# A change to a kernel

A Trainium2 kernel in raw Bass. Each change is traced through the code before it is run; then its result is given, and at the end why.

## The inputs

From the reference program:

~~~python
kernel_name = 'mk_metaformer_d2_conv_nhwc384_r4_db607d'
~~~

The reference program's inputs, by name, type and shape:

~~~text
x: float32 [16, 16, 16, 96]
L0_conv_qkv_w: float32 [288, 96]
L0_conv_qkv_b: float32 [288]
L0_conv_proj_w: float32 [96, 96]
L0_conv_proj_b: float32 [96]
L0_conv_logit_scale: float32 [12, 1, 1]
L0_conv_cpb_w1: float32 [128, 2]
L0_conv_cpb_b1: float32 [128]
L0_conv_cpb_w2: float32 [12, 128]
L0_ffn_W1: float32 [384, 96]
L0_ffn_b1: float32 [384]
L0_ffn_W2: float32 [96, 384]
L0_ffn_b2: float32 [96]
L1_conv_w_q: float32 [96, 96]
L1_conv_b_q: float32 [96]
L1_conv_w_off0: float32 [3, 3, 16, 96]
L1_conv_b_off0: float32 [96]
L1_conv_ln_g: float32 [96]
L1_conv_ln_b: float32 [96]
L1_conv_w_offp: float32 [16, 2]
L1_conv_w_k: float32 [96, 96]
L1_conv_b_k: float32 [96]
L1_conv_w_v: float32 [96, 96]
L1_conv_b_v: float32 [96]
L1_conv_w_o: float32 [96, 96]
L1_conv_b_o: float32 [96]
L1_ffn_gate_w: float32 [96, 4]
L1_ffn_gate_b: float32 [4]
L1_ffn_w1: float32 [4, 96, 384]
L1_ffn_b1: float32 [4, 384]
L1_ffn_w2: float32 [4, 384, 96]
L1_ffn_b2: float32 [4, 96]
~~~

## The kernel

This version passes the check below. Parts that the changes do not touch are left out, as marked.

~~~python
from contextlib import ExitStack
import concourse.bass as bass
from concourse import mybir
F32 = mybir.dt.float32
BF16 = mybir.dt.bfloat16
ALU = mybir.AluOpType
ACT = mybir.ActivationFunctionType
AX = mybir.AxisListType
RMAX = bass.bass_isa.ReduceOp.max
P = 128
IMAGES = 16
SIDE = 16
TOK = SIDE * SIDE
TILES = TOK // P
C = 96
HEADS = 12
HD = C // HEADS
PAIRS = HEADS // 2
SLOT = 64
SPLIT = 6 * HD
MASKROWS = 5
MAXCOL = SPLIT + MASKROWS
# ... lines 23 to 28 left out
QIMG = GROUPS * GIMG
EPSQ = 1e-5
QB = 128.0
LIM = QB - EPSQ
DG = 6
GC = C // DG
EXPERTS = 4
REL = 15 * 15
SHIFT = 4
# ... lines 38 to 45 stand in the diff
        def sb(name, shape, dt=F32):
            return ctx.enter_context(nc.sbuf_tensor(name, shape, dt))
        ident = sb("ident", [P, P])
        identb = sb("identb", [P, P], BF16)
        perm_in = sb("perm_in", [P, P])
        perm_out = sb("perm_out", [P, P])
        flip = sb("flip", [WIN, P])
        mask_q = sb("mask_q", [P, TILES, MASKROWS])
        mask_k = sb("mask_k", [P, TILES, MASKROWS])
# ... lines 55 to 113 left out
        norms = {h: dict(stats=sb(h + "stats", [P, TILES, 6]), mv=sb(h + "mv", [P, TILES, 2]),
                         veps=sb(h + "veps", [P, TILES]), rstd=sb(h + "rstd", [P, TILES])) for h in "ps"}
        f_xn = sb("f_xn", [P, TILES, C])
        b_xn = sb("b_xn", [P, TILES, C])
        f_xnt = sb("f_xnt", [C + 1, TOK])
        b_xnt = sb("b_xnt", [C + 1, TOK])
        xst = sb("xst", [C + 1, TOK])
        sq = sb("sq", [P, TILES, 2, HEADS, HD])
        ss = sb("ss", [P, TILES, 2 * HEADS])
        rn = sb("rn", [P, TILES, 2, HEADS])
        qk = sb("qk", [P, 2, TILES, HEADS, HD])
# ... lines 125 to 130 stand in the diff
        nm = sb("nm", [P, TILES, 2, PAIRS])
        nmr = sb("nmr", [P, TILES, 2, PAIRS])
        prob = sb("prob", [P, 4, 2, TOK])
        ot = sb("ot", [P, 3, TOK])
        rec = sb("rec", [P, TILES, HEADS])
        on = sb("on", [P, TILES, C])
        ont = sb("ont", [C + 1, TOK])
        hb = sb("hb", [P, 3, MT, TOK])
        ycl = sb("ycl", [C, TOK])
        qpad = sb("qpad", [C, 3, SIDE + 2, SIDE])
        tn = sb("tn", [P, TILES, C])
        tnt = sb("tnt", [C, TOK])
        th = sb("th", [C, 2, TOK])
        hat = sb("hat", [C, 2, TOK])
        hatx = sb("hatx", [P, TILES, DG, SIDE])
# ... lines 146 to 154 left out
        ps = ctx.enter_context(nc.psum_tensor("ps", [P, 8, 512], F32))
# ... lines 156 to 162 left out
        xn_dram = nc.dram_tensor("xn_scratch", [TOK, C], F32).ap()
        bt_dram = nc.dram_tensor("bt_scratch", [HEADS, REL], F32).ap()
# ... lines 165 to 171 left out
        def signals(prefix, owner, **counts):
            for k, n in counts.items():
                made[prefix + k] = (Signal(prefix + k, n), owner)
# ... lines 175 to 178 left out
        bias_dma = plain_sem("bias_dma")
        setup_dve = plain_sem("setup_dve")
        setup_pool = plain_sem("setup_pool")
        setup_pe = plain_sem("setup_pe")
        setup_act = plain_sem("setup_act")
        gam = [plain_sem(f"gamma{n}") for n in range(2)]
        gam_all = [plain_sem(f"gamma_all{n}") for n in range(2)]
        gam_ready = [plain_sem(f"gamma_ready{n}") for n in range(2)]
        own_sems = {k: plain_sem(k) for k in ("dve_first", "dve_mid", "dve_last", "dve_sample", "pool_split")}
# ... lines 188 to 194 stand in the diff
        signals("b_", "dve", cl=3, gm=3)
        signals("b_", "act", h=3, y2_sb=3)
        signals("b_", "pe", y2=3)
# ... lines 198 to 205 stand in the diff
        def S(name):
            return made[name][0].sem
        def waits(eng, prefix, i):
            def w(name, k):
                sig = made[prefix + name][0]
                eng.wait_ge(sig.sem, sig.at(i, k))
            return w
        def prime(eng, who):
# ... lines 214 to 216 left out
        settled = {k: plain_sem("settled_" + k) for k in ("sp", "pool", "pe")}
        def settle(eng, who):
            eng.sem_inc(settled[who], 1)
# ... lines 220 to 225 left out
        def run_pass(eng, order, **parts):
            depth = len(parts)
            for j in range(1, depth):
                turn_of(order, {c: p(j - n) for n, (c, p) in enumerate(parts.items()) if j > n})
            with eng.Fori(depth, IMAGES + 1) as j:
                turn_of(order, {c: p(j - n) for n, (c, p) in enumerate(parts.items())})
            for j in range(IMAGES + 1, IMAGES + depth):
                turn_of(order, {c: p(j - n) for n, (c, p) in enumerate(parts.items()) if j - n <= IMAGES})
# ... lines 234 to 236 left out
        class Own:
            def __init__(self, eng, sem):
                self.eng, self.sem, self.n = eng, own_sems[sem], 0
                eng.sem_clear(self.sem)
            def mark(self, ins):
                ins.then_inc(self.sem, 1)
                self.n += 1
                return self.n
            def wait(self, n):
                self.eng.wait_ge(self.sem, n)
            def link(self, ins):
                self.wait(self.mark(ins))
# ... lines 249 to 252 left out
        def _(sp):
            prime(sp, "sp")
            for t, name in loads:
                sp.dma_start(t[:], A[name]).then_inc(weights_in, 16)
            sp.wait_ge(setup_act, 2)
            sp.dma_start(bt_dram, bt_sb[:, :]).then_inc(bt_dma, 16)
            sp.wait_ge(bt_dma, 16)
            for rj in range(8):
                for cj in range(8):
                    src = bt_dram.rearrange("h (r c) -> h r c", c=15)[:, rj:rj + 8, cj:cj + 8]
                    sp.dma_start(ebraw[rj * 8 + cj:rj * 8 + cj + 1, :, :], src).then_inc(bt_dma, 16)
            sp.wait_ge(setup_dve, DSETUP)
            for k in range(3):
                for t in range(TILES):
                    sp.dma_start(bias3[k:k + 1, :, t, :], bpart[:, k, 0:EXPERTS * C].rearrange("p (h n) -> p h n", h=2)).then_inc(bias_dma, 16)
                sp.dma_start(cbias3[k:k + 1, :], bpart[:, k, EXPERTS * C:]).then_inc(bias_dma, 16)
# ... lines 269 to 271 left out
                return ((bass.ds(base + SHIFT * SIDE, P), 0, slice(0, P)),
                        (bass.ds(base + SHIFT * SIDE + P, cut), 1, slice(0, cut)),
                        (bass.ds(base, P - cut), 1, slice(cut, P)))
            def project_a(i):
                w = waits(sp, "a_", i)
                w("xn", 0)
                settle(sp, "sp")
                for rows_, t, part in shifted(i):
# ... lines 280 to 285 stand in the diff
            def finish_a(i):
                w = waits(sp, "a_", i)
                yield
                yield
                w("x1", 1)
                settle(sp, "sp")
                for rows_, t, part in shifted(i):
# ... lines 293 to 299 stand in the diff
                w = waits(sp, "c_", i)
                base = (i - 1) * TOK
                w("xadd", 0)
                settle(sp, "sp")
                sp.dma_start(xraw[:, :, :], x1_dram[bass.ds(base, TOK), :].rearrange("(t p) c -> p t c", p=P)).then_inc(S("c_x_in"), 16)
                yield
                yield
                w("rows_in", 0)
                settle(sp, "sp")
                w("xn", 1)
                settle(sp, "sp")
                sp.dma_start(xn_dram.rearrange("(t p) c -> p t c", p=P), f_xn[:, :, :]).then_inc(S("c_xn_out"), 16)
                for _ in range(ORDER_C.count("o") - 3):
                    yield
                w("t3", 0)
                settle(sp, "sp")
                w("xn_out", 16)
                settle(sp, "sp")
                for g in range(DG):
                    src = xn_dram.rearrange("(r c) (g k) -> r c g k", c=SIDE, g=DG)[:, :, g, :]
                    sp.dma_start(rows[GC * g:GC * g + SIDE, g, :, :], src).then_inc(S("c_rows_in"), 16)
                yield
            def sample_c(i):
                for _ in range(ORDER_C.count("s")):
                    yield
            def attend_c(i):
                for _ in range(ORDER_C.count("a")):
                    yield
            def experts_c(i):
                w = waits(sp, "c_", i)
                base = (i - 1) * TOK
                for _ in range(ORDER_C.count("e") - 1):
                    yield
                w("acc", 2)
                settle(sp, "sp")
                sp.dma_start(out[bass.ds(base, TOK), :].rearrange("(t p) c -> p t c", p=P), acc[:, :, :]).then_inc(S("c_out"), 16)
                yield
            run_pass(sp, ORDER_C, o=offsets_c, s=sample_c, a=attend_c, e=experts_c)
            sp.wait_ge(S("c_out"), (IMAGES + 1) * 16)
        @block.gpsimd
        def _(pool):
# ... lines 341 to 346 left out
            setup(g.memset(stack[:], 0.0))
            setup(g.memset(va[:], 0.0))
            setup(g.memset(rows[:], 0.0))
            setup(g.memset(qpad[:], 0.0))
# ... lines 351 to 353 left out
            pool.wait_ge(setup_pool, 8)
            for t in range(TILES):
                for a, m in ((0, mask_q), (1, mask_k)):
                    setup(g.tensor_copy(stack[:, a, t, :, SPLIT:MAXCOL],
                                        m[:, t:t + 1, :].to_broadcast([P, HEADS, MASKROWS])))
            setup(g.memset(stack[:, 1, :, :, MAXCOL:FULL].rearrange("p t h c -> p (t h) c"), 1.0))
            setup(g.memset(va[:, :, :, HD:HD + 1], 1.0))
            pool.wait_ge(setup_pool, 14)
# ... lines 362 to 404 stand in the diff
                w = waits(pool, "a_", i)
                for _ in range(2):
                    yield
                w("var2", 1)
# ... lines 409 to 415 stand in the diff
            g.partition_all_reduce(ggall[:, 1], gg[:, 1], P, RMAX).then_inc(gam_all[1], 1)
            g.memset(stack[:, :, :, :, SPLIT:MAXCOL], 0.0).then_inc(setup_pool, 1)
            pool.wait_ge(setup_pool, 15)
            def offsets_c(i):
                w = waits(pool, "c_", i)
                yield
                w("var", 1)
                power("p", "c_rstd")
                for _ in range(4):
                    yield
                w("cvar", 1)
                power("p", "c_crstd")
                for _ in range(5):
                    yield
# ... lines 430 to 445 stand in the diff
                w = waits(pool, "c_", i)
                yield
                w("var3", 1)
                power("s", "c_rstd3")
                for _ in range(12):
                    yield
            run_pass(pool, ORDER_C, o=offsets_c, s=sample_c, a=attend_c, e=experts_c)
        @block.vector
        def _(dve):
# ... lines 455 to 467 left out
            setup(v.memset(ont[C:C + 1, :], 1.0))
# ... lines 469 to 480 left out
            for g in range(GROUPS):
                v.tensor_scalar(w1s[:, g1 * g:g1 * (g + 1)], w1[:, g1 * g:g1 * (g + 1)], wmean[0:C, 0, g:g + 1], None, ALU.subtract).then_inc(setup_dve, 1)
                v.tensor_scalar(w2s[:, :, gw * g:gw * (g + 1)], w2[:, :, gw * g:gw * (g + 1)], wmean[:, 1, g:g + 1], None, ALU.subtract).then_inc(setup_dve, 1)
            n[0] += 2 * GROUPS
            setup(v.tensor_copy(bpart[:, 0, :], be2[:]))
            setup(v.tensor_tensor(bres[:], be2[:], bpart[:, 0, :], ALU.subtract))
            setup(v.tensor_copy(bpart[:, 1, :], bres[:]))
            setup(v.tensor_tensor(bpart[:, 2, :], bres[:], bpart[:, 1, :], ALU.subtract))
# ... lines 489 to 493 left out
            def norm(half, own, srcs, eps, ready):
                n = norms[half]
                for t in range(TILES):
                    own.mark(v.bn_stats(n["stats"][:, t, :], srcs[t]))
                own.wait(own.n)
                for t in range(TILES):
                    own.mark(v.bn_aggr(n["mv"][:, t, :], n["stats"][:, t, :]))
                own.wait(own.n)
                v.tensor_scalar(n["veps"][:], n["mv"][:, :, 1], eps, None, ALU.add).then_inc(S(ready), 1)
            def normed(half, dst, srcs):
                n = norms[half]
                for t in range(TILES):
                    ins = v.tensor_scalar(dst[:, t, :], srcs[t], n["mv"][:, t, 0:1], n["rstd"][:, t:t + 1], ALU.subtract, ALU.mult)
# ... lines 507 to 509 left out
            def negmax_parts(own, ts):
                part = lambda k: stack[:, 0, ts, :, MAXCOL + k].rearrange("p t (b a) -> p t a b", a=2)
                own.link(v.tensor_copy(part(0), nm[:, ts]))
                own.link(v.tensor_tensor(nmr[:, ts], nm[:, ts], part(0), ALU.subtract))
                own.link(v.tensor_copy(part(1), nmr[:, ts]))
                return v.tensor_tensor(part(2), nmr[:, ts], part(1), ALU.subtract)
            def divide(own, t, bank):
                o = ps[:, bank, 0:384].rearrange("p (h c) -> p h c", c=32)
                own.link(v.reciprocal(rec[:, t, :], o[:, :, HD]))
                return v.tensor_tensor(on[:, t].rearrange("p (h c) -> p h c", c=HD), o[:, :, 0:HD],
                                       rec[:, t, :].to_broadcast([P, HEADS, HD]), ALU.mult)
            dve.wait_ge(setup_act, ASETUP)
            def project_a(i):
                w = waits(dve, "a_", i)
                own = Own(dve, "dve_first")
                w("x_in", 48)
                v.tensor_copy(kept(i), xin[:])
                norm("p", own, both(xin), 1e-6, "a_var")
                yield
                w("rstd", 1)
                normed("p", f_xn, both(xin)).then_inc(S("a_xn"), 1)
                yield
                w("sq", 2)
# ... lines 533 to 546 stand in the diff
                w = waits(dve, "a_", i)
                own = Own(dve, "dve_mid")
                yield
                for t in range(TILES):
                    w("s", t + 1)
                    own.link(v.tensor_reduce(nm[:, t], ps[:, 2 + 2 * t:4 + 2 * t, 0:PAIRS * WIN].rearrange("p a (b n) -> p a b n", n=WIN),
                                             AX.X, ALU.max, negate=True))
                    negmax_parts(own, slice(t, t + 1)).then_inc(S("a_nm"), 1)
                yield
                yield
                for t in range(TILES):
                    w("exp", t + 1)
# ... lines 559 to 562 left out
            def finish_a(i):
                w = waits(dve, "a_", i)
                own = Own(dve, "dve_last")
# ... lines 566 to 571 left out
                w("proj", 1)
                v.tensor_tensor(xres[:], kept(i), tiles(7, C), ALU.add).then_inc(S("a_x1"), 1)
                w("x1", 1)
                norm("s", own, both(xres), 1e-5, "a_var2")
                yield
                w("rstd2", 1)
                normed("s", b_xn, both(xres)).then_inc(S("a_xn2"), 1)
                yield
                w("y1_sb", 1)
# ... lines 581 to 587 stand in the diff
                dve.wait_ge(gam_all[n], 1)
                own.link(v.tensor_scalar(gs[:, n], ggall[:, n], EPSQ, None, ALU.add))
                own.link(v.reciprocal(gs[:, n], gs[:, n]))
                own.link(v.tensor_scalar(gs[:, n], gs[:, n], QB, None, ALU.mult))
                own.link(v.memset(qs[:], 0.0))
                v.tensor_copy(qs[:, 0:QIMG].rearrange("p (g n) -> p g n", n=GIMG),
                              gs[:, n].to_broadcast([P, GROUPS, GIMG])).then_inc(gam_ready[n], 1)
                dve.wait_ge(gam_ready[n], 1)
            dve.wait_ge(S("a_gm"), IMAGES + 1)
            gammas(0, gm1, qs1)
            with dve.Fori(1, GROUPS + 1) as i:
                own = Own(dve, "dve_first")
                w = waits(dve, "b_", i)
                for u in range(GIMG):
# ... lines 602 to 605 left out
                    own.link(v.tensor_scalar(h0, y1all[:, img].rearrange("p a m n -> p (a m n)"), qs1[:, img], LIM, ALU.mult, ALU.min))
# ... lines 607 to 614 left out
            def offsets_c(i):
                w = waits(dve, "c_", i)
                own = Own(dve, "dve_first")
                own.link(v.tensor_scalar(ycl[:], y2all[:, bass.ds(i - 1, 1), :].rearrange("p a n -> p (a n)"),
# ... lines 619 to 628 left out
                w("rstd", 1)
# ... lines 630 to 637 left out
                w("crstd", 1)
                own.link(normed("p", tn, both(tiles(0, C))))
                row = lambda x: x[:, :].rearrange("p (a c) -> p a c", a=1).to_broadcast([P, TILES, C])
                own.link(v.tensor_tensor(tn[:], tn[:], row(lng), ALU.mult))
# ... lines 642 to 646 left out
                w("tanh", 1)
                flat = lambda x: x[:].rearrange("p a n -> p (a n)")
                own.link(v.scalar_tensor_tensor(flat(th), flat(th), SIDE / 2.0, flat(posc), ALU.mult, ALU.add))
                own.link(v.scalar_tensor_tensor(flat(hat), flat(th), -1.0, flat(th), ALU.mult, ALU.min))
                v.tensor_scalar(flat(hat), flat(hat), 1.0, 0.0, ALU.add, ALU.max).then_inc(S("c_hat"), 1)
                yield
            def sample_c(i):
                w = waits(dve, "c_", i)
                own = Own(dve, "dve_sample")
                for k in range(6):
                    t, b = k // 3, k % 3
                    if k == 0:
                        w("hatx", 1)
                    w("t3", k + 1)
                    hx = hatx[:, t, 2 * b:2 * b + 2, :].rearrange("p g c -> p (g c)")
# ... lines 662 to 668 left out
                    else:
                        own.link(ins)
# ... lines 671 to 674 left out
            def attend_c(i):
                w = waits(dve, "c_", i)
                own = Own(dve, "dve_mid")
# ... lines 678 to 696 left out
            def experts_c(i):
                w = waits(dve, "c_", i)
                own = Own(dve, "dve_last")
# ... lines 700 to 706 left out
                w("rstd3", 1)
                normed("s", b_xn, both(xres)).then_inc(S("c_xn3"), 1)
                yield
                w("gate", 1)
                own.link(v.tensor_copy(sc[:], tiles(7, EXPERTS)))
                own.link(v.tensor_reduce(scm[:], sc[:], AX.X, ALU.max))
                v.tensor_tensor(sc[:], sc[:], scm[:].to_broadcast([P, TILES, EXPERTS]), ALU.subtract).then_inc(S("c_gsub"), 1)
                yield
                w("gexp", 1)
# ... lines 716 to 721 stand in the diff
                    own.mark(v.tensor_tensor(gt[:, t], other, mine, ALU.is_gt))
                    own.mark(v.tensor_tensor(eq[:, t], other, mine, ALU.is_equal))
                own.wait(own.n)
                for t in range(TILES):
# ... lines 726 to 740 stand in the diff
                    w("y", half + 1)
                    for e in range(2):
                        src = acc if half or e else xres
                        for t in range(TILES):
                            ins = v.scalar_tensor_tensor(acc[:, t, :], tiles(7, 2 * C)[:, t, C * e:C * e + C],
                                                         sc[:, t, 2 * half + e:2 * half + e + 1], src[:, t, :], ALU.mult, ALU.add)
                            if e == 0:
                                own.mark(ins)
                        if e == 0:
                            own.wait(own.n)
                    ins.then_inc(S("c_acc"), 1)
                    if half == 0:
                        w("acc", 1)
                        for _ in range(4):
                            yield
                yield
            run_pass(dve, ORDER_C, o=offsets_c, s=sample_c, a=attend_c, e=experts_c)
        @block.scalar
        def _(act):
# ... lines 760 to 768 left out
            act.wait_ge(setup_pe, 4)
            setup(a.copy(bt_sb[:], ps[0:HEADS, 2, 0:REL]))
            act.wait_ge(setup_pe, 5)
            setup(a.activation(ebz[:, 0:6], ps[:, 3, 0:384].rearrange("p (h n) -> p h n", n=WIN), ACT.Tanh, scale=0.5))
            setup(a.activation(ebz[:, 6:12], ps[:, 4, 0:384].rearrange("p (h n) -> p h n", n=WIN), ACT.Tanh, scale=0.5))
            act.wait_ge(setup_dve, DSETUP)
            setup(a.activation(expbias[:], ebz[:].rearrange("p (b a) n -> p a b n", a=2), ACT.Exp))
            setup(a.activation(lscale[:], lscale[:], ACT.Exp))
# ... lines 777 to 784 stand in the diff
                    ins = a.copy(d[:, :, HD * (b + 2):HD * (b + 2) + HD], s_)
                ins.then_inc(ready, 1)
            def turned(w, sig, k, x, t, bank):
                w(sig, k)
                return a.copy(stackt[:, x, :, P * t:P * t + P], bank_bf(bank))
            def project_a(i):
                w = waits(act, "a_", i)
                yield
# ... lines 793 to 808 stand in the diff
                for t in range(TILES):
                    turned(w, "qt", t + 1, 0, t, 2 + 2 * t).then_inc(S("a_qt_sb"), 1)
                    turned(w, "kt", t + 1, 1, t, 3 + 2 * t).then_inc(S("a_kt_sb"), 1)
                yield
                yield
                for t in range(TILES):
                    turned(w, "q2t", t + 1, 0, t, 2 + 2 * t).then_inc(S("a_q2t_sb"), 1)
                yield
                for t in range(TILES):
                    w("st", t + 1)
# ... lines 819 to 823 left out
                for k in range(2):
                    ins = a.copy(ot[:].rearrange("p s (t w n) -> p t s w n", t=TILES, w=2)[:, :, :, k, :],
# ... lines 826 to 828 left out
            def finish_a(i):
                w = waits(act, "a_", i)
                yield
                w("ontp", 1)
                a.copy(ont[0:C, :], ps[0:C, 6, 0:TOK]).then_inc(S("a_ont"), 1)
                yield
                yield
                w("x2t", 1)
                a.copy(b_xnt[0:C, :], ps[0:C, 6, 0:TOK]).then_inc(S("a_x2t_sb"), 1)
                yield
                w("y1", 1)
                for m in range(MT):
                    ins = a.activation(y1all[:, bass.ds(i - 1, 1), m, :].rearrange("p a n -> p (a n)"),
# ... lines 842 to 848 stand in the diff
                for u in range(GIMG):
                    h0 = hb[:, u].rearrange("p m n -> p (m n)")
                    w("cl", u + 1)
                    a.activation(h0, h0, ACT.Gelu).then_inc(S("b_h"), 1)
                for u in range(GIMG):
                    img = bass.ds((i - 1) * GIMG + u, 1)
                    w("y2", u + 1)
                    a.activation(y2all[:, img, k:TOK].rearrange("p a n -> p (a n)"), ps[0:C, u, 0:TOK - k], ACT.Identity, bias=b2[:, 0:1])
                    a.activation(y2all[:, img, 0:k].rearrange("p a n -> p (a n)"), ps[0:C, u, TOK - k:TOK], ACT.Identity,
                                 bias=b2[:, 0:1]).then_inc(S("b_y2_sb"), 1)
            def offsets_c(i):
                w = waits(act, "c_", i)
# ... lines 861 to 863 left out
                a.copy(f_xnt[0:C, :], ps[0:C, 0, 0:TOK]).then_inc(S("c_xnt"), 1)
# ... lines 865 to 868 left out
                a.copy(qpad[:, 0, 1:1 + SIDE, 1:SIDE], qc[:, :, 0:SIDE - 1])
                a.copy(qpad[:, 1, 1:1 + SIDE, :], qc)
                a.copy(qpad[:, 2, 1:1 + SIDE, 0:SIDE - 1], qc[:, :, 1:SIDE]).then_inc(S("c_qpad"), 1)
                w("q_sb", 0)
                a.copy(q_new[:, :], ps[:, 0, TOK:TOK + TILES * C]).then_inc(S("c_q_new"), 1)
# ... lines 874 to 880 left out
                a.copy(tnt[:, :], ps[0:C, 0, 0:TOK]).then_inc(S("c_tnt"), 1)
# ... lines 882 to 884 left out
                yield
                w("mul", 0)
                w("hxt", 1)
                a.copy(hatx[:].rearrange("p t g c -> p (t g c)"), ps[:, 0, 0:2 * C]).then_inc(S("c_hatx"), 1)
                yield
            def sample_c(i):
                w = waits(act, "c_", i)
                w("split", 0)
# ... lines 893 to 900 stand in the diff
                w("kv", 1)
                w("va", 0)
                kv = tiles(1, 2 * C)
# ... lines 904 to 912 stand in the diff
                for t in range(TILES):
                    turned(w, "qt", t + 1, 0, t, 2 + 2 * t).then_inc(S("c_qt_sb"), 1)
                    turned(w, "kt", t + 1, 1, t, 3 + 2 * t).then_inc(S("c_kt_sb"), 1)
                yield
                for u in range(6):
                    yield
                for t in range(TILES):
                    turned(w, "q2t", t + 1, 0, t, 2 + t).then_inc(S("c_q2t_sb"), 1)
                yield
                for u in range(12):
                    w("st", u + 1)
                    if u >= 4:
                        w("pv", u - 3)
                    a.activation(prob[:, u % 4].rearrange("p b n -> p (b n)"), ps[:, 4 + u % 2, :], ACT.Exp,
                                 scale=float(HD) ** -0.5).then_inc(S("c_exp"), 1)
                    if u % 2:
                        yield
                for s in range(3):
                    w("pv", (8, 8, 12)[s])
                    a.copy(ot[:, s, :], ps[:, 2 + s // 2, TOK * (s % 2):TOK * (s % 2) + TOK]).then_inc(S("c_ot"), 1)
                yield
                yield
            def experts_c(i):
                w = waits(act, "c_", i)
                w("ontp", 1)
                a.copy(ont[0:C, :], ps[0:C, 6, 0:TOK]).then_inc(S("c_ont"), 1)
# ... lines 939 to 942 left out
                a.copy(b_xnt[0:C, :], ps[0:C, 6, 0:TOK]).then_inc(S("c_x3t_sb"), 1)
# ... lines 944 to 954 left out
            run_pass(act, ORDER_C, o=offsets_c, s=sample_c, a=attend_c, e=experts_c)
        @block.tensor
        def _(pe):
# ... lines 958 to 961 left out
            def turn(bank, x, t):
                for b in range(PAIRS):
                    ins = m.transpose(bank_bf(bank)[:, b, :], stack[:, x, t].rearrange("p h c -> p (h c)")[:, P * b:P * b + P], identb[:])
# ... lines 965 to 978 left out
                ins = mm(ps[:, 3 + b, 0:384], flip[:], ebraw[:, 6 * b:6 * b + 6, :].rearrange("p h n -> p (h n)"))
            ins.then_inc(setup_pe, 1)
            pe.wait_ge(setup_act, ASETUP)
            pe.wait_ge(setup_dve, DSETUP)
            pe.wait_ge(setup_pool, 14)
            pe.wait_ge(bias_dma, 144)
            def window(t, k):
                return slice(P * t + WIN * k, P * t + WIN * k + WIN)
# ... lines 987 to 994 stand in the diff
                ins.then_inc(S("a_xt"), 1)
                yield
                w("xnt", 1)
# ... lines 998 to 1003 stand in the diff
                w("split", 1)
                w("copies", 1)
                w("ot", 0)
                for t in range(TILES):
                    turn(2 + 2 * t, 0, t).then_inc(S("a_qt"), 1)
                    turn(3 + 2 * t, 1, t).then_inc(S("a_kt"), 1)
                yield
                for t in range(TILES):
                    w("qt_sb", t + 1)
                    w("kt_sb", t + 1)
                    settle(pe, "pe")
# ... lines 1015 to 1026 left out
                for t in range(TILES):
                    w("q2t_sb", t + 1)
                    settle(pe, "pe")
# ... lines 1030 to 1037 left out
                w("va", 1)
                for t in range(TILES):
                    w("prob", t + 1)
                    settle(pe, "pe")
                    for h in range(HEADS):
                        for k in range(2):
# ... lines 1044 to 1046 left out
                            ins = mm(ps[32 * (h % 4):32 * (h % 4) + 32, 2 + k, to:to + WIN], va[r, t, h, :], tile_probs(t)[r, at:at + WIN])
                ins.then_inc(S("a_pv"), 1)
                yield
            def finish_a(i):
                w = waits(pe, "a_", i)
                w("y1_sb", 0)
                w("ot", 1)
                for t in range(TILES):
                    for s in range(3):
                        ins = m.transpose(ps[:, 6 + t, cols(s)], ot[:, s, cols(t)], ident[:])
# ... lines 1057 to 1063 left out
                w("ont", 1)
                for t in range(TILES):
                    ins = mm(tiles(7, C)[:, t, :], ont[:, cols(t)], wproj[:])
                ins.then_inc(S("a_proj"), 1)
                yield
                w("xn2", 1)
                for t in range(TILES):
                    ins = m.transpose(ps[0:C, 6, cols(t)], b_xn[:, t, :], ident[:])
                ins.then_inc(S("a_x2t"), 1)
                yield
                w("x2t_sb", 1)
                for k in range(MT):
# ... lines 1076 to 1082 stand in the diff
                for u in range(GIMG):
                    w("h", u + 1)
                    for k in range(MT):
                        ins = mm(ps[0:C, u, 0:TOK], w2s[:, k, :], hb[:, u, k, :], k == 0, k == MT - 1)
                    ins.then_inc(S("b_y2"), 1)
            pe.wait_ge(S("b_y2_sb"), (GROUPS + 1) * GIMG)
            def offsets_c(i):
                w = waits(pe, "c_", i)
                w("hatx", 0)
# ... lines 1092 to 1102 left out
                w("xnt", 1)
# ... lines 1104 to 1108 left out
                w("qpad", 1)
                w("q_new", 1)
                for t in range(TILES):
                    o = tiles(0, C)[:, t, :]
                    for k in range(9):
                        r0 = 8 * t + k // 3
                        mm(o, qpad[:, k % 3, r0:r0 + 8, :].rearrange("p r c -> p (r c)"), wconv[:, k, :], k == 0, False)
# ... lines 1116 to 1120 left out
                w("cg", 1)
# ... lines 1122 to 1125 left out
                w("tnt", 1)
                for k in range(2):
                    ins = mm(ps[0:C, 0, TOK * k:TOK * k + TOK], woffp[:, k, :], tnt[:])
# ... lines 1129 to 1135 left out
            def sample_c(i):
                w = waits(pe, "c_", i)
# ... lines 1138 to 1147 left out
                for t in range(TILES):
                    ins = m.transpose(ps[0:C, 1, cols(t)], xs[:, t, :], ident[:])
                ins.then_inc(S("c_xst"), 1)
                yield
                w("xst_sb", 1)
                for t in range(TILES):
                    ins = mm(tiles(1, 2 * C)[:, t, :], xst[:, cols(t)], wkv[:])
                ins.then_inc(S("c_kv"), 1)
                yield
# ... lines 1157 to 1162 stand in the diff
                w("on", 0)
                for t in range(TILES):
                    turn(2 + 2 * t, 0, t).then_inc(S("c_qt"), 1)
                    turn(3 + 2 * t, 1, t).then_inc(S("c_kt"), 1)
                yield
                w("qt_sb", 2)
                w("kt_sb", 2)
                for u in range(12):
                    t, pq, a = u // 6, u // 2 % 3, u % 2
# ... lines 1172 to 1184 left out
                w("q2t_sb", 2)
                w("va", 1)
                def values(u):
                    pq, k, a = u // 4, u // 2 % 2, u % 2
                    w("exp", u + 1)
                    for b in range(2):
                        h = 2 * b + a
                        ins = mm(ps[32 * h:32 * h + 32, 2 + pq // 2, TOK * (pq % 2):TOK * (pq % 2) + TOK],
                                 va[:, k, 4 * pq + h, :], prob[:, u % 4, b, :], k == 0, k == 1)
                    ins.then_inc(S("c_pv"), 1)
                for u in range(12):
                    pq, k, a = u // 4, u // 2 % 2, u % 2
                    if u >= 2:
                        w("exp", u - 1)
# ... lines 1199 to 1210 left out
                w("ot", 3)
                for t in range(TILES):
                    for s in range(3):
                        ins = m.transpose(ps[:, 4 + t, cols(s)], ot[:, s, cols(t)], ident[:])
                    ins.then_inc(S("c_otr"), 1)
                yield
            def experts_c(i):
                w = waits(pe, "c_", i)
# ... lines 1219 to 1224 left out
                w("ont", 1)
                for t in range(TILES):
                    ins = mm(tiles(7, C)[:, t, :], ont[:, cols(t)], wo[:])
# ... lines 1228 to 1268 left out
            run_pass(pe, ORDER_C, o=offsets_c, s=sample_c, a=attend_c, e=experts_c)
def _constants():
# ... lines 1271 to 1296 left out
    tb = np.stack(np.meshgrid(d, d, indexing="ij"), axis=-1) / np.float32(7) * np.float32(8)
# ... lines 1298 to 1303 left out
    c["posc"] = np.ascontiguousarray(np.tile(np.stack([y, x], 1), (DG, 1, 1)).astype(np.float32))
# ... lines 1305 to 1362 left out
~~~

## The check

Each version is built for the chip and then run in the instruction-level simulator with its race detector on. The run must end, and the outputs must be finite and agree with the reference within bounds. A version can fail by a data race, a semaphore race, a deadlock, NaN or inf, wrong values, a read of memory that it has not written, or a refusal by the build. The simulator fills memory that was never written with NaN and refuses most reads of bytes that still belong to an earlier tile.

## Change 1, to the kernel above

~~~diff
--- before.py
+++ after.py
@@ -38,8 +38,8 @@
 def spread(**stages):
     rounds = max(stages.values())
     return "".join(p for r in range(rounds) for p, n in stages.items() if (r + 1) * n // rounds > r * n // rounds)
-ORDER_A = spread(f=5, a=5, p=4)
-ORDER_C = spread(e=4, a=3, s=2) + spread(e=9, a=5, s=4, o=7) + spread(a=8, s=3, o=3)
+ORDER_A = spread(a=5, f=5, r=1, p=3)
+ORDER_C = spread(e=4, a=3, s=3, o=2) + spread(e=9, a=5, s=4, o=5) + spread(a=8, s=2, o=3)
 def build_program(nc, A, out):
     ctx = ExitStack()
     with ctx:
@@ -125,6 +125,7 @@
         res = sb("res", [P, 2, TILES, HEADS, HD])
         stack = sb("stack", [P, 2, TILES, HEADS, SLOT], BF16)
         stackt = sb("stackt", [P, 2, PAIRS, TOK], BF16)
+        qkv_sb = sb("qkv_sb", [P, TILES, 3 * C])
         v_new = sb("v_new", [P, TILES, HEADS, HD])
         q_new = sb("q_new", [P, TILES * C])
         va = sb("va", [P, TILES, HEADS, 32])
@@ -188,7 +189,7 @@
         signals("a_", "sp", x_in=48, x1_out=48)
         signals("a_", "dve", var=1, xn=1, ss=1, qk=2, nm=2, prob=2, on=2, x1=1, var2=1, xn2=1, gm=1)
         signals("a_", "pool", rstd=1, rn=1, va=1, split=1, rstd2=1)
-        signals("a_", "act", xnt=1, sq=2, v=2, copies=1, qt_sb=2, kt_sb=2, q2t_sb=2, exp=2, ot=1, ont=1,
+        signals("a_", "act", xnt=1, sq=2, qkv_sb=2, v=1, copies=1, qt_sb=2, kt_sb=2, q2t_sb=2, exp=2, ot=1, ont=1,
                 x2t_sb=1, y1_sb=1)
         signals("a_", "pe", xt=1, qkv=2, qt=2, kt=2, s=2, q2t=2, st=2, pv=1, otr=2, ontp=1, proj=1,
                 x2t=1, y1=1)
@@ -198,8 +199,8 @@
         signals("c_", "sp", x_in=16, xn_out=16, rows_in=16 * DG, out=16)
         signals("c_", "dve", ycl=1, xadd=1, var=1, xn=1, cvar=1, cn=1, hat=1, mul=6, xs=1, nm=12, parts=1,
                 on=2, x3=1, var3=1, xn3=1, gsub=1, acc=2)
-        signals("c_", "pool", rstd=1, crstd=1, va=1, split=1, rstd3=1)
-        signals("c_", "act", xnt=1, qpad=1, q_new=1, cg=1, tnt=1, tanh=1, hatx=1, q_sb=1, xst_sb=1, k_sb=1, v=1,
+        signals("c_", "pool", rstd=1, crstd=1, va=1, qsplit=1, split=1, rstd3=1)
+        signals("c_", "act", xnt=1, qpad=1, q_new=1, cg=1, tnt=1, tanh=1, hatx=1, q_sb=1, xst_sb=1, k_sb=1, v=1, qcopies=1,
                 copies=1, qt_sb=2, kt_sb=2, q2t_sb=2, exp=12, ot=3, ont=1, x3t_sb=1, gexp=1, h=8)
         signals("c_", "pe", yt=1, xt=1, qc=1, q=1, conv=1, tt=1, offs=1, hxt=1, t3=6, xst=1, kv=1,
                 qt=2, kt=2, s=12, q2t=2, st=12, pv=12, otr=2, ontp=1, proj=1, x3t=1, gate=1, h1=8, y=2)
@@ -280,6 +281,8 @@
                     sp.dma_start(xin[part, t, :], A["x"][rows_, :]).then_inc(S("a_x_in"), 16)
                 for _ in range(ORDER_A.count("p")):
                     yield
+            def split_a(i):
+                yield
             def attend_a(i):
                 for _ in range(ORDER_A.count("a")):
                     yield
@@ -293,7 +296,7 @@
                     sp.dma_start(x1_dram[rows_, :], xres[part, t, :]).then_inc(S("a_x1_out"), 16)
                 for _ in range(ORDER_A.count("f") - 2):
                     yield
-            run_pass(sp, ORDER_A, p=project_a, a=attend_a, f=finish_a)
+            run_pass(sp, ORDER_A, p=project_a, r=split_a, a=attend_a, f=finish_a)
             sp.wait_ge(S("a_x1_out"), (IMAGES + 1) * 48)
             sp.wait_ge(gam_ready[1], 1)
             def offsets_c(i):
@@ -362,43 +365,50 @@
             def power(half, ready):
                 n = norms[half]
                 g.tensor_tensor(n["rstd"][:], n["veps"][:], neghalf[:, 0:TILES], ALU.pow).then_inc(S(ready), 1)
-            def values_in(w, rises, ready):
+            def values_in(w, ready):
                 w("pv", 0)
-                w("v", rises)
+                w("v", 1)
                 settle(pool, "pool")
                 g.tensor_copy(va[:, :, :, 0:HD], v_new[:]).then_inc(ready, 1)
-            def split(own, ready):
-                flat = lambda v: v.rearrange("p a t h c -> p (a t h) c")
-                one = lambda v, a: v[:, a].rearrange("p t h c -> p (t h) c")
-                st, rs = flat(stack[:]), flat(res[:])
-                src = flat(qk[:])
-                own.link(g.tensor_copy(st[:, :, 0:HD], src))
-                own.link(g.tensor_tensor(rs, src, st[:, :, 0:HD], ALU.subtract))
-                own.link(g.tensor_copy(st[:, :, HD:2 * HD], rs))
-                q, k, rq, rk = one(stack, 0), one(stack, 1), one(res, 0), one(res, 1)
-                own.mark(g.tensor_tensor(q[:, :, 2 * HD:3 * HD], rq, q[:, :, HD:2 * HD], ALU.subtract))
-                own.mark(g.tensor_tensor(k[:, :, 5 * HD:6 * HD], rk, k[:, :, HD:2 * HD], ALU.subtract))
-                own.mark(g.tensor_copy(q[:, :, 4 * HD:5 * HD], rq))
-                own.wait(own.n)
-                g.tensor_copy(k[:, :, 3 * HD:4 * HD], rk).then_inc(ready, 1)
+            def split(own, which, ready):
+                one = lambda v, x: v[:, x].rearrange("p t h c -> p (t h) c")
+                if len(which) == 2:
+                    one = lambda v, x: v.rearrange("p a t h c -> p (a t h) c")
+                first = which[:1]
+                part = lambda x, k, of=one: of(stack[:], x)[:, :, HD * k:HD * k + HD]
+                for x in first:
+                    own.link(g.tensor_copy(part(x, 0), one(qk[:], x)))
+                    own.link(g.tensor_tensor(one(res[:], x), one(qk[:], x), part(x, 0), ALU.subtract))
+                    own.link(g.tensor_copy(part(x, 1), one(res[:], x)))
+                for x in which:
+                    of = lambda v, x: v[:, x].rearrange("p t h c -> p (t h) c")
+                    own.mark(g.tensor_tensor(part(x, (2, 5)[x], of), of(res[:], x), part(x, 1, of), ALU.subtract))
+                    ins = g.tensor_copy(part(x, (4, 3)[x], of), of(res[:], x))
+                    if x == which[-1]:
+                        ins.then_inc(ready, 1)
+                    else:
+                        own.mark(ins)
             def project_a(i):
                 w = waits(pool, "a_", i)
-                own = Own(pool, "pool_split")
                 w("var", 1)
                 power("p", "a_rstd")
                 yield
                 yield
+                w("qk", 0)
                 w("ss", 1)
                 g.tensor_tensor(rn[:].rearrange("p t a h -> p (t a h)"), ss[:].rearrange("p t h -> p (t h)"),
                                 neghalf[:, 0:2 * TILES * HEADS], ALU.pow).then_inc(S("a_rn"), 1)
                 yield
+            def split_a(i):
+                w = waits(pool, "a_", i)
+                own = Own(pool, "pool_split")
                 w("qk", 2)
                 w("q2t", 0)
                 settle(pool, "pool")
-                split(own, S("a_split"))
+                split(own, (0, 1), S("a_split"))
                 yield
             def attend_a(i):
-                values_in(waits(pool, "a_", i), 2, S("a_va"))
+                values_in(waits(pool, "a_", i), S("a_va"))
                 for _ in range(5):
                     yield
             def finish_a(i):
@@ -409,7 +419,7 @@
                 power("s", "a_rstd2")
                 for _ in range(3):
                     yield
-            run_pass(pool, ORDER_A, p=project_a, a=attend_a, f=finish_a)
+            run_pass(pool, ORDER_A, p=project_a, r=split_a, a=attend_a, f=finish_a)
             pool.wait_ge(gam[0], 1)
             g.partition_all_reduce(ggall[:, 0], gg[:, 0], P, RMAX).then_inc(gam_all[0], 1)
             pool.wait_ge(gam[1], 1)
@@ -430,16 +440,21 @@
             def sample_c(i):
                 w = waits(pool, "c_", i)
                 own = Own(pool, "pool_split")
-                for _ in range(8):
-                    yield
-                w("k_sb", 1)
+                for _ in range(5):
+                    yield
                 w("q_sb", 1)
                 w("q2t", 0)
                 settle(pool, "pool")
-                split(own, S("c_split"))
+                split(own, (0,), S("c_qsplit"))
+                for _ in range(3):
+                    yield
+                w("k_sb", 1)
+                w("kt", 0)
+                settle(pool, "pool")
+                split(own, (1,), S("c_split"))
                 yield
             def attend_c(i):
-                values_in(waits(pool, "c_", i), 1, S("c_va"))
+                values_in(waits(pool, "c_", i), S("c_va"))
                 for _ in range(16):
                     yield
             def experts_c(i):
@@ -533,14 +548,17 @@
                 own.link(v.tensor_reduce(ss[:], sq[:].rearrange("p t a h c -> p t (a h) c"), AX.X, ALU.add))
                 v.tensor_scalar(ss[:], ss[:], 1e-24, None, ALU.max).then_inc(S("a_ss"), 1)
                 yield
+            def split_a(i):
+                w = waits(dve, "a_", i)
+                own = Own(dve, "dve_sample")
+                w("qkv_sb", 2)
                 w("rn", 1)
                 for t in range(TILES):
                     own.link(v.tensor_tensor(rn[:, t, 0, :], rn[:, t, 0, :], lscale[:], ALU.mult))
                 w("split", 0)
                 w("copies", 0)
                 for t in range(TILES):
-                    w("v", t + 1)
-                    v.tensor_tensor(qk[:, :, t], ps[:, t, 0:2 * C].rearrange("p (a h c) -> p a h c", a=2, c=HD),
+                    v.tensor_tensor(qk[:, :, t], qkv_sb[:, t, 0:2 * C].rearrange("p (a h c) -> p a h c", a=2, c=HD),
                                     rn[:, t].to_broadcast([P, 2, HEADS, HD]), ALU.mult).then_inc(S("a_qk"), 1)
                 yield
             def attend_a(i):
@@ -581,7 +599,7 @@
                 v.tensor_reduce(gm1[:, bass.ds(i - 1, 1)], y1all[:, bass.ds(i - 1, 1)].rearrange("p a m n -> p (a m n)"),
                                 AX.X, ALU.max, apply_absolute_value=True).then_inc(S("a_gm"), 1)
                 yield
-            run_pass(dve, ORDER_A, p=project_a, a=attend_a, f=finish_a)
+            run_pass(dve, ORDER_A, p=project_a, r=split_a, a=attend_a, f=finish_a)
             def gammas(n, gm, qs):
                 v.tensor_reduce(gg[:, n], gm[:, 0:QIMG].rearrange("p (g n) -> p g n", n=GIMG), AX.X, ALU.max).then_inc(gam[n], 1)
                 own = Own(dve, "dve_first")
@@ -716,6 +734,7 @@
                 own.link(v.tensor_reduce(scs[:], sc[:], AX.X, ALU.add))
                 own.link(v.reciprocal(scs[:], scs[:]))
                 own.link(v.tensor_tensor(sc[:], sc[:], scs[:].to_broadcast([P, TILES, EXPERTS]), ALU.mult))
+                yield
                 for t in range(TILES):
                     other = sc[:, t:t + 1, :].to_broadcast([P, EXPERTS, EXPERTS])
                     mine = sc[:, t, :].to_broadcast([P, EXPERTS, EXPERTS])
@@ -726,15 +745,16 @@
                     own.mark(v.tensor_tensor(eq[:, t], eq[:, t], tri[:], ALU.mult))
                 own.wait(own.n)
                 own.link(v.tensor_tensor(gt[:], gt[:], eq[:], ALU.add))
+                yield
                 own.link(v.tensor_reduce(eq[:, :, :, 0], gt[:], AX.X, ALU.add))
                 own.link(v.tensor_scalar(eq[:, :, :, 0], eq[:, :, :, 0], 1.5, None, ALU.is_lt))
                 own.link(v.tensor_tensor(sc[:], sc[:], eq[:, :, :, 0], ALU.mult))
+                yield
                 own.link(v.tensor_reduce(scs[:], sc[:], AX.X, ALU.add))
                 own.link(v.tensor_scalar(scs[:], scs[:], 1e-9, None, ALU.add))
                 own.link(v.reciprocal(scs[:], scs[:]))
                 own.link(v.tensor_tensor(sc[:], sc[:], scs[:].to_broadcast([P, TILES, EXPERTS]), ALU.mult))
-                for _ in range(4):
-                    yield
+                yield
                 for half in range(2):
                     if half == 0:
                         w("out", 0)
@@ -777,8 +797,9 @@
             setup(a.activation(w1s[:], w1s[:], ACT.Sign))
             setup(a.activation(w2s[:], w2s[:], ACT.Sign))
             act.wait_ge(setup_pool, 14)
-            def copies(ready):
-                for x, b in ((0, 3), (1, 2)):
+            def copies(which, ready):
+                for x in which:
+                    b = (3, 2)[x]
                     d = stack[:, x].rearrange("p t h c -> p (t h) c")
                     s_ = qk[:, x].rearrange("p t h c -> p (t h) c")
                     a.copy(d[:, :, HD * b:HD * b + HD], s_)
@@ -793,16 +814,21 @@
                 w("xt", 1)
                 a.copy(f_xnt[0:C, :], ps[0:C, 0, 0:TOK]).then_inc(S("a_xnt"), 1)
                 yield
+                w("qk", 0)
+                w("v", 0)
                 for t in range(TILES):
                     w("qkv", t + 1)
                     a.activation(sq[:, t].rearrange("p a h c -> p (a h c)"), ps[:, t, 0:2 * C], ACT.Square).then_inc(S("a_sq"), 1)
+                    a.copy(qkv_sb[:, t, :], ps[:, t, 0:3 * C]).then_inc(S("a_qkv_sb"), 1)
+                yield
+            def split_a(i):
+                w = waits(act, "a_", i)
                 w("va", 0)
-                for t in range(TILES):
-                    a.copy(v_new[:, t].rearrange("p h c -> p (h c)"), ps[:, t, 2 * C:3 * C]).then_inc(S("a_v"), 1)
-                yield
+                w("qkv_sb", 2)
+                a.copy(v_new[:].rearrange("p t h c -> p t (h c)"), qkv_sb[:, :, 2 * C:3 * C]).then_inc(S("a_v"), 1)
                 w("q2t", 0)
                 w("qk", 2)
-                copies(S("a_copies"))
+                copies((0, 1), S("a_copies"))
                 yield
             def attend_a(i):
                 w = waits(act, "a_", i)
@@ -842,7 +868,7 @@
                                        ps[:, 6 + m // 2, TOK * (m % 2):TOK * (m % 2) + TOK], ACT.Identity, bias=b1[:, m:m + 1])
                 ins.then_inc(S("a_y1_sb"), 1)
                 yield
-            run_pass(act, ORDER_A, p=project_a, a=attend_a, f=finish_a)
+            run_pass(act, ORDER_A, p=project_a, r=split_a, a=attend_a, f=finish_a)
             with act.Fori(1, GROUPS + 1) as i:
                 w = waits(act, "b_", i)
                 k = SHIFT * SIDE
@@ -893,8 +919,12 @@
                 w("copies", 0)
                 w("q_new", 1)
                 a.copy(qk[:, 0].rearrange("p t h c -> p (t h c)"), q_new[:, :]).then_inc(S("c_q_sb"), 1)
-                for _ in range(6):
-                    yield
+                for _ in range(5):
+                    yield
+                w("q2t", 0)
+                w("q_sb", 1)
+                copies((0,), S("c_qcopies"))
+                yield
                 w("xst", 1)
                 a.copy(xst[0:C, :], ps[0:C, 1, 0:TOK]).then_inc(S("c_xst_sb"), 1)
                 yield
@@ -904,9 +934,9 @@
                 a.copy(qk[:, 1].rearrange("p t h c -> p t (h c)"), kv[:, :, 0:C]).then_inc(S("c_k_sb"), 1)
                 a.copy(v_new[:].rearrange("p t h c -> p t (h c)"), kv[:, :, C:2 * C]).then_inc(S("c_v"), 1)
                 yield
-                w("q2t", 0)
+                w("kt", 0)
                 w("k_sb", 1)
-                copies(S("c_copies"))
+                copies((1,), S("c_copies"))
                 yield
             def attend_c(i):
                 w = waits(act, "c_", i)
@@ -987,8 +1017,7 @@
             def project_a(i):
                 w = waits(pe, "a_", i)
                 yield
-                w("qk", 0)
-                w("v", 0)
+                w("qkv_sb", 0)
                 w("xn", 1)
                 for t in range(TILES):
                     ins = mm(ps[0:C, 0, cols(t)], f_xn[:, t, :], perm_in[:])
@@ -998,6 +1027,7 @@
                 for t in range(TILES):
                     mm(ps[:, t, 0:3 * C], f_xnt[:, cols(t)], wqkv[:]).then_inc(S("a_qkv"), 1)
                 yield
+            def split_a(i):
                 yield
             def attend_a(i):
                 w = waits(pe, "a_", i)
@@ -1076,7 +1106,7 @@
                     ins = mm(ps[:, 6 + k // 2, TOK * (k % 2):TOK * (k % 2) + TOK], w1s[:, cols(k)], b_xnt[0:C, :])
                 ins.then_inc(S("a_y1"), 1)
                 yield
-            run_pass(pe, ORDER_A, p=project_a, a=attend_a, f=finish_a)
+            run_pass(pe, ORDER_A, p=project_a, r=split_a, a=attend_a, f=finish_a)
             with pe.Fori(1, GROUPS + 1) as i:
                 w = waits(pe, "b_", i)
                 w("y2_sb", 0)
@@ -1157,6 +1187,8 @@
                 yield
             def attend_c(i):
                 w = waits(pe, "c_", i)
+                w("qsplit", 1)
+                w("qcopies", 1)
                 w("split", 1)
                 w("copies", 1)
                 w("ot", 0)
~~~

### Trace

1. Hunks in order.
   - `ORDER_A` gains a part `r`; `ORDER_C` is re-spread.
   - New buffer `qkv_sb` (2 x 288 fp32, 2304 bytes per partition).
   - Signals: `a_qkv_sb=2`, `a_v=1`, `c_qsplit`, `c_qcopies`.
   - sp, pool, dve, act and pe get `split_a`; pass A becomes four deep.
   - Pool `split` takes `which`, and its last `own.wait` goes; `rn` gains `w("qk", 0)`.
   - Pool `sample_c` splits q at one step and k at a later one, waiting on `q2t` and `kt`.
   - DVE forms `qk` from `qkv_sb`; the experts' four yields are spread out.
   - ACT copies PSUM banks 0 and 1 into `qkv_sb`; `copies` takes `which`, with q copies in `sample_c` before `xst`.
   - PE waits `qkv_sb` instead of `qk` and `v`; `attend_c` also waits `qsplit` and `qcopies`.

2. Pass A order. `spread(a=5, f=5, r=1, p=3)` gives a1 f1, a2 f2 p1, a3 f3, a4 f4 p2, a5 f5 r p3. At trip j the images are p=j, r=j-1, a=j-2, f=j-3. Project now yields three times on pool, dve, act and pe, and `split_a` once, so the counts agree.

3. Is `qkv_sb` overwritten while DVE still reads it? ACT at p3(j) holds `w("qk", 0)` and `w("v", 0)`. DVE's `a_qk` for image j-1 follows its reads, and ACT's own `a_v` follows the v read. DVE's first read has `w("qkv_sb", 2)`. All 3*C columns of both tiles are written before it, so both ends are held.

4. PSUM banks 0 and 1 in pass A: PE writes `ps[0:C, 0, ...]` after `w("qkv_sb", 0)`. The signal is on ACT's copy, which stands behind the Square on a queue the Trainium skill's PSUM page calls strict FIFO. DVE no longer reads these banks. `rn` is rewritten by pool only after `w("qk", 0)`, when DVE has used it.

5. Trips of r(j-1). DVE waits `rn` and `qkv_sb`, both raised in trip j-1. Pool waits `q2t` of image j-2, which PE raises in attend at this same trip; r stands after a5, so the producer is earlier in the order. ACT's `w("va", 0)` is met by pool at a1. No inversion appears here.

6. The lost `own.wait`: three marks in pass A have no wait before the next `sem_clear`. Are they ordered before it? PE a1 waits `split`. In full trips pool's `w("var2", 1)` follows PE's finish work, which is queued behind that a1. At j=3, with no f, pool's `w("var", 1)` follows DVE's `w("s", 1)`, itself behind `split`. The final Pool instruction has then signalled. In C, the first link of the k split waits for count 5, which needs the outstanding fourth mark as well. No failure is established.

7. Column slots: pool writes q 0, 1, 2, 4 and k 0, 1, 5, 3; ACT writes q 3, 5 and k 2, 4. They are disjoint and all are filled. Pool touches only SBUF, which is legal.

8. Pass C counts: e 4+9=13, a 3+5+8=16, s 3+4+2=9, o 2+5+3=10. Pool `sample_c` yields 5+3+1=9; ACT yields 5+1+3=9; DVE experts still have four yields there. The totals agree.

9. The order itself, expanded by rounds:
   - e1; e2 a1 s1 o1; e3 a2 s2; e4 a3 s3 o2;
   - e5; e6 a4 o3; e7 s4; e8 a5 o4; e9 s5; e10 a6 o5; e11 s6; e12 a7 o6; e13 a8 s7 o7;
   - a9; a10; a11 o8; a12 s8; a13; a14 o9; a15; a16 s9 o10.

10. Where does the q work land? On pool, five yields precede `w("q_sb", 1)` and `w("q2t", 0)`, so it is s6. On ACT, five yields precede `w("q2t", 0)` and `copies((0,), ...)`, so it is s6 too. At trip j, sample has image j-1, and `q2t` with k=0 asks for every image up to j-2. Image j-2 is the one attend works on in this same trip.

11. When is `c_q2t` of image j-2 raised? ACT's attend does the first turns at a1, yields six times over a2 to a7, and reads q2t at a8. PE's score loop of twelve, two a step, fits a2 to a7. PE's exact raise stands in lines 1172 to 1184, left out. It needs `parts`, which follows all twelve maxima, so a8 (a7 at the earliest) is what the printed steps allow. Both come after s6. Before the change the split and the copies stood at s9, after a16.

12. Is a wait on a later step harmless? Only if PE and DVE reach a8 without anything ACT issues after s6. ACT is stopped at s6 and cannot issue e12, a7, o6, e13 or a8.

13. What do PE and DVE meet before a8? Both have e12, a7, o6 and e13 first. DVE's experts: gate, yield, gexp, then four yields (now spread) to `w("y", 1)`, then four yields to `w("y", 2)` and the closing yield. With 13 steps in all, `w("y", 1)` is e9 and `w("y", 2)` is e13. So DVE waits for the second y before its a8, where the last parts would be formed.

14. Who makes that y? PE, from ACT's `c_h`, eight per image, four per half. PE's second half goes into bank 7, which DVE's e9 has to free (`c_acc` 1). ACT's h lines, 944 to 954, are left out; the printed pace of four steps per half puts the last h at e12 or e13, behind s6 on ACT.

15. The cycle at j=4, the first trip with experts:
    - ACT s6 waits `c_q2t` of image 2, raised by PE at a8.
    - PE stands before a8 at e13, needing `c_h` 8 of image 1 for y.
    - ACT's last h stands behind s6.
    - DVE waits at e13 for `c_y` 2, so `c_parts` of image 2 cannot come either.
    
    Queues are in order, so none of them moves. Pool is held at s6 by the same `w("q2t", 0)`, which also holds back `c_crstd` at o6.

16. Could trip 3 escape? There is no e at j=3, so PE may reach a8 if o6 needs nothing from a blocked engine; the hang would then come at trip 4. The k half is sound: `w("kt", 0)` at s9 asks for turns made at a1.

17. Weighing. Pass A holds, with `qkv_sb` closed by `w("qk", 0)` and `w("v", 0)`. The fault is the q split and q copies at s6, waiting for `q2t` from a8 of the same trip while ACT's remaining expert steps are needed to get there. It would occur on every schedule, since it follows from queue order. The doubt lies in the unseen steps of h and q2t. The forecast is a deadlock in pass C.

Verdict before the run: it deadlocks (chance of passing: 12 in 100).

### Result

The version failed with a semaphore race.

~~~text
SemaphoreRace: Pool (I-570) clears semaphore 117:pool_split from 8 to 0 but is not ordered after these increments of it, which may then land after it:
  Pool (I-564) (incremented it to 8)
~~~

## Trying a fix

Pool I-570 clears `pool_split`; Pool I-564 made it 8. In pass C, the three links and one mark of the q split make 4, and the k split adds three links, 7, and a marked `tensor_tensor`, 8. The closing `tensor_copy` signals only `c_split`. Nothing waits for 8 before the next `sample_c` clears the semaphore in `Own`. Step 6 covers the fourth mark but leaves out the eighth. The change dropped `own.wait(own.n)` from `split`. The repair must wait for every mark. That wait goes before the closing copy. The same line also adds a wait to pass A, whose marks 4 to 6 have no wait in `split`, and to the q half.

~~~diff
--- before.py
+++ after.py
@@ -384,4 +384,6 @@
                     of = lambda v, x: v[:, x].rearrange("p t h c -> p (t h) c")
                     own.mark(g.tensor_tensor(part(x, (2, 5)[x], of), of(res[:], x), part(x, 1, of), ALU.subtract))
+                    if x == which[-1]:
+                        own.wait(own.n)
                     ins = g.tensor_copy(part(x, (4, 3)[x], of), of(res[:], x))
                     if x == which[-1]:
~~~

The waits become 6 in pass A and 4 and 8 in pass C. Each counts only marks already issued on Pool, so it adds no cycle, and each stands ahead of the next clear. Space and signal counts stay. The risk is a fault that the race hid: the `q2t` wait of the q half at s6 may still stop Pool and ACT on a later step of the same trip. The left-out steps decide that, so a pass is only somewhat likelier than not. Chance of passing: 62 in 100.

The patched version deadlocked.

~~~text
DeadlockException: Deadlock detected!
simulate(): machine quiescent with 52 timeline(s) still parked — deadlock:
  core 0 I-1737: parked on SemWait { wait: SyncWait { sync_type: semaphore, id: 239, ant_name: Some("c_y"), wait_mode: sem_ge_reg, wait_value: None, wait_reg: Some("DVE_tmp_1734") }, receive_overhead_ns: 7 }
  core 0 I-1738: parked on DeviceAcquire { device: Engine { engine: DVE, component: WAIT_STAGE }, role: OTHER, parts: DeviceParts { mask: 65535, mode: 0 } }
  core 0 I-1740: parked on DeviceAcquire { device: Engine { engine: DVE, component: WAIT_STAGE }, role: OTHER, parts: DeviceParts { mask: 65535, mode: 0 } }
  core 0 I-1741: parked on DeviceAcquire { device: Engine { engine: DVE, component: WAIT_STAGE }, role: OTHER, parts: DeviceParts { mask: 65535, mode: 0 } }
[cut]
~~~

### A second try, on top of the first

The run names no `pool_split` race: the first fault is gone, and one that it hid shows. DVE I-1737 is parked on `c_y`; I-1738, I-1740 and I-1741 wait for DVE's WAIT_STAGE. The other timelines are cut. The likely cycle is that of steps 13 to 15. After five yields ACT stands at s6, in the round of e11, and waits for `q2t` of the image in attend. PE likely raises that at a8, behind e12, a7, o6 and e13. DVE's second `c_y` wait is at e13, and that y needs ACT's last `c_h`, issued after s6. The repair puts the q half after a8. The order has `e13 a8 s7 o7`, so a sixth yield on ACT and Pool does so; dropping the wait would let the q slots be overwritten before the turns.

~~~diff
--- before.py
+++ after.py
@@ -443,5 +443,5 @@
                 w = waits(pool, "c_", i)
                 own = Own(pool, "pool_split")
-                for _ in range(5):
+                for _ in range(6):
                     yield
                 w("q_sb", 1)
@@ -449,5 +449,5 @@
                 settle(pool, "pool")
                 split(own, (0,), S("c_qsplit"))
-                for _ in range(3):
+                for _ in range(2):
                     yield
                 w("k_sb", 1)
@@ -922,10 +922,9 @@
                 w("q_new", 1)
                 a.copy(qk[:, 0].rearrange("p t h c -> p (t h c)"), q_new[:, :]).then_inc(S("c_q_sb"), 1)
-                for _ in range(5):
+                for _ in range(6):
                     yield
                 w("q2t", 0)
                 w("q_sb", 1)
                 copies((0,), S("c_qcopies"))
-                yield
                 w("xst", 1)
                 a.copy(xst[0:C, :], ps[0:C, 1, 0:TOK]).then_inc(S("c_xst_sb"), 1)
~~~

At s7 ACT has already passed its own `q2t` waits of a8, so its new place adds no stop, and Pool waits only for work ahead of s7. The yields stay 9: 6+2+1 on Pool, 6+1+1+1 on ACT, with `xst` still at s7. The k half stays at s9, and the `own.wait` counts stay 4 and 8. What remains is a crossing of other parts in the new `ORDER_C` that left-out lines hide; that is the smaller risk. Chance of passing: 82 in 100.

The patched version passed the check.

The pass confirms that `own.wait(own.n)` and the later q step together cure both faults; the patched version was not run on a chip. The first patched run tested the wait alone, and neither the Pool nor the ACT move was tested alone. The first try says that the line also adds a wait to pass A; the race message names only the clear from 8 in pass C, so no run shows that pass A needed it. The cycle through `c_h` and a8 rests partly on left-out lines. The q half gives up one step, s6 for s7, but still stands apart from the k half at s9.

## Why change 1 failed

Two rules decide the case. A clear must be ordered after every earlier increment of its semaphore. The Trainium skill's PSUM page gives the reason: semaphore operations run on the sequencer, which waits for earlier instructions to be dispatched, not completed. A late increment would leave 1 after the clear, so the next `link` could pass before its copy has landed. A chip is therefore exposed too (not run). The wait before the last copy of `split` protected these lines before the change.

The second rule follows from queue order: on its own engine, a wait must not stand ahead of anything that the producer of its signal needs, directly or through the queues of other engines. Before the change, the q split and q copies stood at s9, behind all of attend.

The trace in hindsight. Step 6 asked the right question and closed it too early: "the first link of the k split waits for count 5, which needs the outstanding fourth mark as well." The k split's own mark was never followed to the next trip's `sem_clear`. Pass A's route through PE, DVE and `var` was not repeated for pass C, where Pool reaches s1 with no wait derived from `c_split`. Step 16 calls the k half sound, which holds for its `kt` wait only; its mark is the increment that raced.

The forecast deadlock was real but second: it showed once the race was mended. The stop on `c_y` and the pass with the q half at s7 agree with steps 10 to 15. On step 16's question, the stop on `c_y` rules out a hang at trip 3, which has no experts; the printed part of the message does not give the trip. Step 17 named one fault, and its weighing left out the race.

To carry over. When a wait on a counting semaphore is removed, list every increment up to the last one and find the wait on the clearing engine that follows each before the next clear, separately for each pass that uses it. When a wait moves to an earlier step, check that its producer's work does not need anything queued behind it.
